# A change to a kernel

A Trainium2 kernel in raw Bass. Each change is traced through the code before it is run; then its result is given, and at the end why.

## The inputs

From the reference program:

~~~python
kernel_name = 'mk_perceiver_d2_seqx_r8_c82c2b'
~~~

The reference program's inputs, by name, type and shape:

~~~text
x: float32 [128, 32, 128]
ctx_768: float32 [128, 257, 96]
L0_xattn_Wq: float32 [128, 1024]
L0_xattn_Wk: float32 [96, 1024]
L0_xattn_Wv: float32 [96, 1024]
L0_xattn_Wo: float32 [1024, 128]
L0_xattn_bo: float32 [128]
L0_attn_Wq: float32 [128, 16, 64]
L0_attn_Wk: float32 [128, 16, 64]
L0_attn_Wv: float32 [128, 16, 64]
L0_attn_Wo: float32 [16, 64, 128]
L0_attn_proj: float32 [64, 64]
L0_attn_W1: float32 [128, 512]
L0_attn_b1: float32 [512]
L0_attn_W2: float32 [512, 128]
L0_attn_b2: float32 [128]
L0_attn_ln1_g: float32 [128]
L0_attn_ln1_b: float32 [128]
L0_attn_ln2_g: float32 [128]
L0_attn_ln2_b: float32 [128]
L0_ffn_gate_w: float32 [8, 128]
L0_ffn_w1: float32 [8, 128, 128]
L0_ffn_b1: float32 [8, 128]
L0_ffn_w2: float32 [8, 128, 128]
L0_ffn_b2: float32 [8, 128]
L0_ffn_w3: float32 [8, 128, 128]
L0_ffn_b3: float32 [8, 128]
L0_ffn_sw1: float32 [256, 128]
L0_ffn_sw2: float32 [256, 128]
L0_ffn_sw3: float32 [128, 256]
L1_xattn_q_w: float32 [128, 128]
L1_xattn_q_b: float32 [128]
L1_xattn_kv_w: float32 [96, 256]
L1_xattn_kv_b: float32 [256]
L1_xattn_proj_w: float32 [128, 128]
L1_xattn_proj_b: float32 [128]
L1_attn_Wq: float32 [128, 128]
L1_attn_Wk: float32 [128, 128]
L1_attn_Wv: float32 [128, 128]
L1_attn_Wo: float32 [128, 128]
L1_attn_bo: float32 [128]
L1_ffn_gate_w: float32 [32, 128]
L1_ffn_expert_gate: float32 [32, 64, 128]
L1_ffn_expert_up: float32 [32, 64, 128]
L1_ffn_expert_down: float32 [32, 128, 64]
L1_ffn_shared_gate_w: float32 [64, 128]
L1_ffn_shared_up_w: float32 [64, 128]
L1_ffn_shared_down_w: float32 [128, 64]
~~~

## The kernel

This version passes the check below. Parts that the changes do not touch are left out, as marked.

~~~python
from contextlib import ExitStack
import numpy as np
import concourse.bass as bass
from concourse import mybir
F32 = mybir.dt.float32
F32R = mybir.dt.float32r
ACT = mybir.ActivationFunctionType
ALU = mybir.AluOpType
AX = mybir.AxisListType
B, N, D = 128, 32, 128
P = 128
T = B * N // P
SEQ = P // N
C, CA = 96, 97
NK = 257
H = 16
HG = 4
DH0 = 64
DH1 = D // H
EPS_LN = 1e-5
# ... lines 21 to 25 left out
def at(ap, t):
    return ap[:, bass.ds(t, 1), :].rearrange("p t n -> p (t n)")
class Chain:
    def __init__(self, eng, sem, per_tile):
        self.eng, self.sem, self.per, self.base, self.n = eng, sem, per_tile, 0, 0
    def tile(self, t):
        self.base, self.n = t * self.per, 0
    def done(self, ins):
        self.n += 1
        ins.then_inc(self.sem, 1)
        self.eng.wait_ge(self.sem, self.base + self.n)
    def end(self):
        assert self.n == self.per, (self.n, self.per)
# ... lines 39 to 41 left out
        sb = lambda n, s: ctx.enter_context(nc.sbuf_tensor(n, s, F32))
        self.x = sb("x", [P, T, D])
        self.stats = sb("stats", [P, T, 6])
        self.mean = sb("mean", [P, T])
# ... lines 46 to 48 left out
        self.rstd = sb("rstd", [P, T])
        self.ident = sb("ident", [P, P])
        self.sems = []
        self.ps = ctx.enter_context(nc.psum_tensor("ps", [P, 8, 512], F32))
    def sem(self, name):
        self.sems.append(self.nc.alloc_semaphore(name))
        return self.sems[-1]
# ... lines 56 to 59 left out
def add_to_x_and_count(nc, k, chain, t, psum, bias, xs=None):
    xt = at(k.x, t)
    chain.done(nc.vector.tensor_tensor(xt, psum, xt, ALU.add))
    chain.done(nc.vector.tensor_tensor(xt, xt, bias, ALU.add))
    nc.vector.nop(nofuse=True)
    return nc.vector.bn_stats(at(k.stats, t), xt)
def rstd_dve(nc, k, dve, ln, eps):
    col = lambda n: k.stats[:, :, n:n + 1].rearrange("p t o -> p (t o)")
    h = k.half
    nc.vector.tensor_tensor(h[:, 0, :], col(1), col(4), ALU.add)
    nc.vector.tensor_tensor(h[:, 1, :], col(1), col(4), ALU.subtract)
    nc.vector.tensor_tensor(h[:, 2, :], col(2), col(5), ALU.add).then_inc(ln, 1)
    dve.wait_ge(ln, 1)
    nc.vector.tensor_scalar(k.mean[:, :], h[:, 0, :], 0.5, None, ALU.mult)
    nc.vector.tensor_tensor(h[:, 3, :], h[:, 1, :], h[:, 1, :], ALU.mult)
    nc.vector.tensor_scalar(h[:, 4, :], h[:, 2, :], 1.0 / D, eps, ALU.mult, ALU.add).then_inc(ln, 1)
    dve.wait_ge(ln, 2)
    nc.vector.scalar_tensor_tensor(k.var_eps[:, :], h[:, 3, :], 0.25, h[:, 4, :], ALU.mult, ALU.add).then_inc(ln, 1)
    dve.wait_ge(ln, 4)
    nc.vector.reciprocal(k.rstd[:, :], k.std[:, :]).then_inc(ln, 1)
    dve.wait_ge(ln, 5)
# ... lines 81 to 83 left out
def normalise(nc, k, out, t):
    return nc.vector.tensor_scalar(out, at(k.x, t), k.mean[:, bass.ds(t, 1)], k.rstd[:, bass.ds(t, 1)],
                                   ALU.subtract, ALU.mult)
def split(nc, dve, hi, lo, src, count, n):
    nc.vector.tensor_copy(hi, src).then_inc(count, 1)
    dve.wait_ge(count, n + 1)
    return nc.vector.tensor_tensor(lo, src, hi.bitcast(F32), ALU.subtract)
# ... lines 91 to 94 left out
def stage_xattn(nc, k, name, w, ctx_t, ctx_k, ctx_l, last_mask, scratch, next_loads,
                x_dram=None, ident=None):
    first = name == "l0"
    with ExitStack() as ctx:
        sb = lambda n, s: ctx.enter_context(nc.sbuf_tensor(f"{name}_{n}", s, F32))
        sem = lambda n: k.sem(f"{name}_{n}")
# ... lines 101 to 103 left out
        bo = sb("bo", [P, D])
        W = sb("W", [B, H, D])
        w_in = sem("w_in")
        ps = k.ps
        with ExitStack() as prep:
            psb = lambda n, s: prep.enter_context(nc.sbuf_tensor(f"{name}_{n}", s, F32))
            psem = lambda n: k.sem(f"{name}_{n}")
            made = psem("made")
            moved = psem("moved")
# ... lines 113 to 122 left out
                hm, qb = psb("hm", [P, H]), psb("qb", [P, 1])
# ... lines 124 to 222 left out
        xn = sb("xn", [P, D])
        xnT = sb("xnT", [P, P])
# ... lines 225 to 227 left out
        den = sb("den", [P, 2, HG])
        rden = sb("rden", [P, 2, HG])
        pT = sb("pT", [P, 2, HG * P])
# ... lines 231 to 236 left out
        S_B, T_B, A_B, O_B = 0, 4, 6, 7
        ln, xn_ok, xt_mm, xt_sb = sem("ln"), sem("xn_ok"), sem("xt_mm"), sem("xt_sb")
        q_mm, q_sb, s_mm, nm_ok = sem("q_mm"), sem("q_sb"), sem("s_mm"), sem("nm_ok")
        exp_ok, norm_ok, t_mm = sem("exp_ok"), sem("norm_ok"), sem("t_mm")
        pt_a, pt_v, o_mm, o_sb = sem("pt_a"), sem("pt_v"), sem("o_mm"), sem("o_sb")
        out_mm, x_ok, steps, last_ok = sem("out_mm"), sem("x_ok"), sem("steps"), sem("last_ok")
# ... lines 243 to 246 left out
        def tiles(eng, tile):
            tile(0, 0, 1, first=True)
            with eng.Fori(0, (T - 4) // 2) as i:
                tile(2 * i + 1, 1, i + 2)
                tile(2 * i + 2, 0, i + 2)
            tile(T - 3, 1, T // 2)
            tile(T - 2, 0, T // 2, x_after=False)
            tile(T - 1, 1, None, x_after=False, last=True)
# ... lines 255 to 280 left out
        def _(pe):
# ... lines 282 to 289 left out
            def scores(b, j, after):
                for hg in range(HG):
                    if after is not None:
                        pe.wait_ge(exp_ok, 4 * after + hg + 1)
                    last_i = nc.tensor.matmul(ps[:, S_B + hg, 0:NK], q1[:, j, hg, b, :],
                                              ctxT[:, j, b * NK:b * NK + NK], start=True, stop=True)
                    if hg % 2:
                        last_i.then_inc(s_mm, 1)
# ... lines 298 to 361 left out
        def _(dve):
# ... lines 363 to 374 left out
            def divide(u, b):
                par = b % 2
                dve.wait_ge(exp_ok, 4 * u + 4)
                chain.done(nc.vector.reciprocal(rden[:, par, :], den[:, par, :]))
                nc.vector.tensor_tensor(last_p[:, HG * b:HG * b + HG], probs[:, par, :, NK - 1], rden[:, par, :],
                                        ALU.mult)
                for hg in range(HG):
                    pr = probs[:, par, hg, 0:NK - 1]
                    last_i = nc.vector.tensor_scalar(pr, pr, rden[:, par, hg:hg + 1], None, ALU.mult)
                last_i.then_inc(norm_ok, 1)
            def residual(t):
                dve.wait_ge(out_mm, t + 1)
                add_to_x_and_count(nc, k, chain, t, ps[:, A_B, 0:D], bo[:, :]).then_inc(x_ok, 1)
# ... lines 388 to 427 left out
        def _(act):
# ... lines 429 to 431 left out
            def exps(u, par):
                for hg in range(HG):
                    if hg % 2 == 0:
                        act.wait_ge(nm_ok, 2 * u + hg // 2 + 1)
                    nc.scalar.activation(probs[:, par, hg, :], ps[:, S_B + hg, 0:NK], ACT.Exp,
                                         bias=nmax[:, par, hg:hg + 1], accum_out=den[:, par, hg:hg + 1]
                                         ).then_inc(exp_ok, 1)
            def tile(t, j, fills, first=False, x_after=True, last=False):
                for b in range(SEQ):
                    u = 4 * t + b
                    if b < SEQ - 1 or not last:
                        exps(u + 1, (b + 1) % 2)
                    act.wait_ge(t_mm, u + 1)
                    nc.scalar.copy(pT[:, 0, :], ps[:, T_B, :]).then_inc(pt_a, 1)
                    act.wait_ge(o_mm, u + 1)
                    nc.scalar.copy(oT[:, j, :, b, :], ps[0:CA, O_B, :].rearrange("c (h n) -> c h n", h=H)
                                   ).then_inc(o_sb, 1)
                    if b == SEQ - 2 and x_after:
                        turned(t + 2)
# ... lines 451 to 459 left out
def performer_weights(nc, ctx, w):
    sizes = {"wqT": [P, H // 2, D], "wkT": [P, H // 2, D], "projT": [P, DH0], "wq": [P, H * DH0], "wk": [P, H * DH0],
# ... lines 462 to 466 left out
    bufs = {n: ctx.enter_context(nc.sbuf_tensor(f"enc_{n}", size, F32)) for n, size in sizes.items()}
    return bufs, [(bufs[n], w[n]) for n in sizes]
def stage_performer(nc, k, bufs):
    HALF = 8 * DH0
    dn = float(DH0) ** -0.25
    with ExitStack() as ctx:
        sb = lambda n, s: ctx.enter_context(nc.sbuf_tensor(f"enc_{n}", s, F32))
        ps = k.ps
# ... lines 475 to 478 left out
        with ExitStack() as att:
            sb = lambda n, s: att.enter_context(nc.sbuf_tensor(f"enc_{n}", s, F32))
            sem = lambda n: k.sem(f"enc_{n}")
            wq, wk, wv, wo, blocks, mask = [bufs[n] for n in ("wq", "wk", "wv", "wo", "blocks", "mask")]
# ... lines 483 to 486 left out
            with ExitStack() as prep:
                psb = lambda n, s: prep.enter_context(nc.sbuf_tensor(f"enc_{n}", s, F32))
# ... lines 489 to 495 left out
                made, moved, ln = psem("made"), psem("moved"), psem("ln_a")
                xn_ok, xt_mm, xt_sb = psem("xn_ok_a"), psem("xt_mm_a"), psem("xt_sb_a")
                d_mm, max_ok, steps, fin = psem("d_mm"), psem("max_ok"), psem("steps_a"), psem("fin")
                block = prep.enter_context(nc.Block())
                @block.tensor
                def _(pe):
# ... lines 502 to 509 left out
                    def turn(g, j):
                        pe.wait_ge(xn_ok, g + 1)
                        for n in range(4):
                            last = nc.tensor.transpose(ps[:, 4 + j, n * P:n * P + P], xn4[:, j, n, :], k.ident[:, :])
                        last.then_inc(xt_mm, 1)
# ... lines 515 to 539 left out
                def _(dve):
# ... lines 541 to 545 left out
                    def normal(g, j):
                        for n in range(4):
                            last = normalise(nc, k, xn4[:, j, n, :], 4 * g + n)
                        last.then_inc(xn_ok, 1)
# ... lines 550 to 587 left out
            xn, xr = sb("xn", [P, D]), sb("xr", [P, D])
            xnT = sb("xnT", [P, P])
# ... lines 590 to 594 left out
            va = sb("va", [P, H, DH0 + 1])
            sm = sb("sm", [P, 4, 512])
            at_sb, atT = sb("at", [P, 1024]), sb("atT", [P, 1024])
            diag, mx, cc = sb("diag", [P, H]), sb("mx", [P, H]), sb("cc", [P, H])
# ... lines 599 to 685 left out
            def _(pe):
# ... lines 687 to 690 left out
                def step(t, front=True, x_after=True):
# ... lines 692 to 710 left out
            def _(act):
# ... lines 712 to 730 left out
                def step(t, fr=True, x_after=True):
                    act.wait_ge(qt_mm, t + 1)
                    nc.scalar.activation(qfT[:, :], both(RA), ACT.Copy, bias=EPS_KERN).then_inc(qt_ok, 1)
                    if fr:
                        for part in range(4):
                            front(t + 1, part)
                    act.wait_ge(at_mm, t + 1)
                    nc.scalar.copy(atT[:, :], both(RB)).then_inc(atT_ok, 1)
                    if fr:
                        front(t + 1, 4)
                    if x_after:
                        x_next(t + 2)
# ... lines 743 to 751 left out
            def _(dve):
# ... lines 753 to 774 left out
                def divide(t, half):
                    dve.wait_ge(o_mm, 2 * t + half + 1)
                    pair = (RB, RA)[half]
                    for par in range(2):
                        src = ps[:, pair + par, 0:260].rearrange("p (n e) -> p n e", e=65)
# ... lines 780 to 782 left out
                    for par in range(2):
                        src = ps[:, pair + par, 0:260].rearrange("p (n e) -> p n e", e=65)
# ... lines 785 to 789 left out
                def residual(t):
                    normalise(nc, k, xr[:, :], t).then_inc(xr_ok, 1)
                    dve.wait_ge(xr_ok, t + 1)
                    dve.wait_ge(wo_mm, t + 1)
                    nc.vector.tensor_tensor(at(res, t), ps[:, RA, 0:D], xr[:, :], ALU.add).then_inc(res_ok, 1)
                    dve.wait_ge(res_ok, t + 2)
                    nc.vector.nop(nofuse=True)
                    nc.vector.bn_stats(at(k.stats, t), at(res, t))
# ... lines 798 to 800 left out
                def step(t, fr=True, x_after=True):
                    if fr:
                        parts(t + 1)
                    mask_s(t, 0)
                    mask_s(t, 1)
                    if fr:
                        front_q(t + 1)
                    if x_after:
                        dve.wait_ge(xt_mm, t + 2)
                        x_norm(t + 2)
                    divide(t, 0)
                    divide(t, 1)
                    residual(t)
# ... lines 814 to 830 left out
        with ExitStack() as net:
# ... lines 832 to 840 left out
            ln, n1, n2, o1_ok = sem("ln"), sem("n1"), sem("n2"), sem("o1_ok")
# ... lines 842 to 845 left out
            def _(pe):
                def turn(t, j):
                    pe.wait_ge(stage_ok, t + 1)
                    nc.tensor.transpose(ps[:, 0, 0:P], staged[:, j, :], k.ident[:, :]).then_inc(tr_mm, 1)
# ... lines 850 to 876 left out
            def _(dve):
# ... lines 878 to 894 left out
                def count(t):
                    dve.wait_ge(y_ok, t + 1)
                    nc.vector.nop(nofuse=True)
                    nc.vector.bn_stats(at(k.stats, t), at(res, t))
# ... lines 899 to 915 left out
            def _(act):
                rstd_act(nc, k, act, ln)
                def turn(t):
                    act.wait_ge(tr_mm, t + 1)
                    nc.scalar.copy(o1T[:, :], ps[:, 0, 0:P]).then_inc(tr_ok, 1)
                def expo(t, j):
                    act.wait_ge(z_ok, t + 1)
                    nc.scalar.activation(ez[:, :], z[:, j, :], ACT.Exp).then_inc(e_ok, 1)
# ... lines 924 to 961 left out
        with ExitStack() as end:
            sem = lambda n: k.sem(f"fin_{n}")
            centred = end.enter_context(nc.sbuf_tensor("fin_centred", [P, 2, D], F32))
            ln, sub, st = sem("ln"), sem("sub"), sem("st")
# ... lines 966 to 970 left out
            def _(dve):
# ... lines 972 to 975 left out
                def add(t, j):
# ... lines 977 to 979 left out
                def count(t):
                    dve.wait_ge(st, t + 1)
                    nc.vector.nop(nofuse=True)
                    nc.vector.bn_stats(at(k.stats, t), at(k.x, t))
# ... lines 984 to 994 left out
def ranked_mask(nc, dve, count, s, gt, eq, lower, mask, n, keep, base):
    shape = [P, T, n, n]
# ... lines 997 to 1008 left out
def router_logits(nc, k, ctx, name, gate, gate_in, n_experts, logits, sb, sem):
    xn, xnT = sb("xn_r", [P, 2, D]), sb("xnT_r", [P, 2, P])
    xn_ok, xt_mm, xt_sb, lg_mm = sem("xn_ok_r"), sem("xt_mm_r"), sem("xt_sb_r"), sem("lg_mm")
    ps = k.ps
# ... lines 1013 to 1035 left out
def stage_moe0(nc, k, w):
    ED = E0 * D
    with ExitStack() as ctx:
        sb = lambda n, s: ctx.enter_context(nc.sbuf_tensor(f"m0_{n}", s, F32))
        ps = k.ps
# ... lines 1041 to 1047 left out
        with ExitStack() as r:
            rsb = lambda n, s: r.enter_context(nc.sbuf_tensor(f"m0_{n}", s, F32))
            rsem = lambda n: k.sem(f"m0_{n}")
            gate, lower = rsb("gate", [P, E0]), rsb("lower", [P, E0, E0])
            lg, mx = rsb("lg", [P, T, E0]), rsb("mx", [P, T])
            gt, eq = rsb("gt", [P, T, E0, E0]), rsb("eq", [P, T, E0, E0])
            g_in, w_in, ln, st, ex = rsem("g_in"), rsem("w_in"), rsem("ln"), rsem("st"), rsem("ex")
# ... lines 1055 to 1097 left out
        with ExitStack() as m:
            sb = lambda n, s: m.enter_context(nc.sbuf_tensor(f"m0_{n}", s, F32))
            sem = lambda n: k.sem(f"m0_{n}")
            xn, xnT = sb("xn", [P, D]), sb("xnT", [P, P])
# ... lines 1102 to 1107 left out
            H1, X3, HT, UP, XT = 0, 2, 4, 6, 7
# ... lines 1109 to 1113 left out
            def _(pe):
                def turn(t):
                    pe.wait_ge(xn_ok, t + 1)
                    nc.tensor.transpose(ps[:, XT, 0:P], xn[:, :], k.ident[:, :]).then_inc(xt_mm, 1)
# ... lines 1118 to 1127 left out
                def step(t, nxt=True):
                    pe.wait_ge(x_ok, t + 1)
# ... lines 1130 to 1137 left out
                    if nxt:
                        pe.wait_ge(xt_sb, t + 2)
# ... lines 1140 to 1156 left out
                pe.wait_ge(xt_sb, 1)
# ... lines 1158 to 1164 left out
            def _(act):
                def turn(t):
                    act.wait_ge(xt_mm, t + 1)
                    nc.scalar.copy(xnT[:, :], ps[:, XT, 0:P]).then_inc(xt_sb, 1)
# ... lines 1169 to 1173 left out
                def step(t, nxt=True):
                    if nxt:
                        turn(t + 1)
                    act.wait_ge(ht_mm, t + 1)
                    nc.scalar.copy(hT[:, :], both(HT)).then_inc(ht_ok, 1)
                    if nxt:
                        silus(t + 1)
                turn(0)
                silus(0)
                with act.Fori(0, T - 1) as t:
                    step(t)
                step(T - 1, nxt=False)
            @block.vector
            def _(dve):
                dve.sem_inc(x_ok, 1)
                dve.sem_inc(y2_ok, 1)
                chain = Chain(dve, steps, 2)
                def weigh(t):
                    dve.wait_ge(h1_mm, t + 1)
                    nc.vector.tensor_tensor(ex(z[:, :]), ex(both(H1)), col(score, t), ALU.mult).then_inc(z_raw, 1)
                    dve.wait_ge(sa_ok, t + 1)
                    nc.vector.tensor_tensor(sh[:, :], ps[:, UP, 2 * P:4 * P], sa[:, :], ALU.mult).then_inc(sh_ok, 1)
                def step(t, nxt=True, nxt2=True):
                    chain.tile(t)
                    xt = at(k.x, t)
                    dve.wait_ge(zo_mm, t + 1)
                    nc.vector.tensor_tensor(xt, ps[:, XT, P:P + D], xt, ALU.add).then_inc(x_ok, 1)
                    dve.wait_ge(x3_mm, t + 1)
                    nc.vector.tensor_tensor(ex(g3[:, :]), ex(both(X3)), col(gain, t), ALU.mult).then_inc(g3_raw, 1)
                    if nxt:
                        weigh(t + 1)
                    if nxt2:
                        dve.wait_ge(xt_mm, t + 2)
                        normalise(nc, k, xn[:, :], t + 2).then_inc(xn_ok, 1)
                    dve.wait_ge(x2_mm, t + 1)
                    nc.vector.tensor_tensor(x2[:, :], both(HT), b2[:, :], ALU.add).then_inc(y2_ok, 1)
                    dve.wait_ge(y2_ok, t + 2)
                    dve.wait_ge(g3_ok, t + 1)
                    chain.done(nc.vector.tensor_tensor(x2[:, :], x2[:, :], g3[:, :], ALU.mult))
                    nc.vector.tensor_reduce(y[:, :], x2[:, :].rearrange("p (e d) -> p d e", e=E0), AX.X,
                                            ALU.add).then_inc(x2_ok, 1)
                    dve.wait_ge(x2_ok, t + 1)
                    chain.done(nc.vector.tensor_tensor(xt, xt, y[:, :], ALU.add))
                    nc.vector.nop(nofuse=True)
                    nc.vector.bn_stats(at(k.stats, t), xt)
                    chain.end()
                normalise(nc, k, xn[:, :], 0).then_inc(xn_ok, 1)
                weigh(0)
                dve.wait_ge(xt_mm, 1)
                normalise(nc, k, xn[:, :], 1).then_inc(xn_ok, 1)
                with dve.Fori(0, T - 2) as t:
                    step(t)
                step(T - 2, nxt2=False)
                step(T - 1, nxt=False, nxt2=False)
            @block.gpsimd
            def _(pool):
                def bias1(t):
                    pool.wait_ge(z_raw, t + 1)
                    nc.gpsimd.tensor_tensor(z[:, :], z[:, :], b1[:, :], ALU.add).then_inc(z_ok, 1)
                def step(t, nxt=True):
                    nc.gpsimd.tensor_tensor(ex(mb3[:, :]), ex(b3[:, :]), col(mask, t), ALU.mult).then_inc(mb3_ok, 1)
                    pool.wait_ge(mb3_ok, t + 1)
                    pool.wait_ge(g3_raw, t + 1)
                    nc.gpsimd.tensor_tensor(g3[:, :], g3[:, :], mb3[:, :], ALU.add).then_inc(g3_ok, 1)
                    pool.wait_ge(g3_ok, t + 1)
                    if nxt:
                        bias1(t + 1)
                bias1(0)
                with pool.Fori(0, T - 1) as t:
# ... lines 1243 to 1250 stand in the diff
    with ExitStack() as ctx:
# ... lines 1252 to 1448 stand in the diff
    NU = len(UNITS)
    COLS = (E1 + 1) * I1
    NPAIR = E1 // 2
    with ExitStack() as ctx:
        sb = lambda n, s: ctx.enter_context(nc.sbuf_tensor(f"m1_{n}", s, F32))
        ps = k.ps
        comb = sb("comb", [P, T, E1 + 1])
        wg, wu, wd = sb("wg", [P, COLS]), sb("wu", [P, COLS]), sb("wd", [P, NPAIR + 1, D])
        wide = ctx.enter_context(nc.sbuf_tensor("m1_wide", [P, 4, E1 * I1], F32R))
        loads = [(wg, w["wg"]), (wu, w["wu"]), (wd, w["wd"])]
        with ExitStack() as r:
            rsb = lambda n, s: r.enter_context(nc.sbuf_tensor(f"m1_{n}", s, F32))
# ... lines 1461 to 1468 left out
            g_in, w_in, ln, st, sg = rsem("g_in"), rsem("w_in"), rsem("ln"), rsem("st"), rsem("sg")
# ... lines 1470 to 1473 left out
            def _(sp):
                sp.dma_start(gate[:, :], w["gate"]).then_inc(g_in, 16)
                sp.dma_start(lower[:, :, :], w["lower"]).then_inc(g_in, 16)
                for dst, src in loads:
                    sp.dma_start(dst[:], src).then_inc(w_in, 16)
# ... lines 1479 to 1485 left out
            def _(act):
                rstd_act(nc, k, act, ln)
# ... lines 1488 to 1491 left out
            def _(dve):
                rstd_dve(nc, k, dve, ln, EPS_LN)
                vector(dve)
                dve.wait_ge(w_in, 16 * len(loads))
                for n, src in enumerate((wg, wu)):
                    split(nc, dve, wide[:, 2 * n, :], wide[:, 2 * n + 1, :], src[:, 0:E1 * I1], halves, n)
# ... lines 1498 to 1500 left out
                nc.vector.tensor_reduce(gs[:, :, :], four, AX.X, ALU.add).then_inc(st, 1)
                dve.wait_ge(st, 1)
                ranked_mask(nc, dve, st, gs, gt[:, :, :, :], eq[:, :, :, :], lower, gm[:, :, :], 8, 4, 1)
                nc.vector.tensor_tensor(four, four, gm[:, :, :, None].to_broadcast([P, T, 8, 4]), ALU.mult).then_inc(st, 1)
# ... lines 1505 to 1514 left out
                nc.vector.scalar_tensor_tensor(rest[:, :, :], rest[:, :, :], 0.0, sc[:, :, :], ALU.is_lt,
                                               ALU.mult).then_inc(st, 1)
                dve.wait_ge(st, 10)
                nc.vector.tensor_reduce(tot[:, :], rest[:, :, :], AX.X, ALU.add).then_inc(st, 1)
# ... lines 1519 to 1521 left out
                nc.vector.reciprocal(tot[:, :], tot[:, :]).then_inc(st, 1)
# ... lines 1523 to 1525 left out
        with ExitStack() as m:
            sb = lambda n, s: m.enter_context(nc.sbuf_tensor(f"m1_{n}", s, F32))
            sem = lambda n: k.sem(f"m1_{n}")
            xn, xnT = sb("xn", [P, D]), sb("xnT", [P, 2, P])
# ... lines 1530 to 1533 left out
            (xn_ok, xt_mm, xt_sb, gu_mm, sg_ok, hh_raw, hh_ok, tr_mm, tr_ok, dn_mm, out_mm, x_ok, steps) = [sem(n) for n in (
                "xn_ok xt_mm xt_sb gu_mm sg_ok hh_raw hh_ok tr_mm tr_ok dn_mm out_mm x_ok steps").split()]
            G_B, T_B, ACC, XT = 0, 4, 6, 7
            block = m.enter_context(nc.Block())
            @block.tensor
            def _(pe):
                def turn(t):
                    pe.wait_ge(xn_ok, t + 1)
                    nc.tensor.transpose(ps[:, XT, 0:P], xn[:, :], k.ident[:, :]).then_inc(xt_mm, 1)
# ... lines 1543 to 1599 left out
            def _(act):
                def turn(t, j):
                    act.wait_ge(xt_mm, t + 1)
                    nc.scalar.copy(xnT[:, j, :], ps[:, XT, 0:P]).then_inc(xt_sb, 1)
# ... lines 1604 to 1607 left out
                def moved(g, j, v):
                    par = (NU * j + g) % 2
                    p, n = (P, 512) if UNITS[g] > 1 else (I1, P)
                    act.wait_ge(tr_mm, v + 1)
                    nc.scalar.copy(hT[0:p, par, 0:n], ps[0:p, T_B + par, 0:n]).then_inc(tr_ok, 1)
                def tile(t, j, last=False):
                    for g in range(NU):
                        v = NU * t + g
                        if g < NU - 1:
                            silu(g + 1, j, v + 1)
                        elif not last:
                            silu(0, 1 - j, v + 1)
                        if g == 1 and not last:
                            turn(t + 1, 1 - j)
                        moved(g, j, v)
# ... lines 1623 to 1630 left out
            def _(dve):
                def weights(t, j):
                    nc.vector.tensor_scalar(comb_t[:, j, :], at(comb, t), 1.0, None, ALU.mult)
                def up(g, j, v):
                    par, n = (NU * j + g) % 2, UNITS[g] * I1
                    dve.wait_ge(sg_ok, v + 1)
                    nc.vector.tensor_tensor(hh[:, par, 0:n], ps[:, G_B + 2 * par + 1, 0:n], sg[:, par, 0:n],
                                            ALU.mult).then_inc(hh_raw, 1)
                def parts(t, j):
                    dve.wait_ge(xt_sb, t + 1)
                    split(nc, dve, xh[:, j, :], xl[:, j, :], xnT[:, j, :], xh_ok, t).then_inc(xs_ok, 1)
                def out(t):
                    dve.wait_ge(dn_mm, NU * t + NU)
                    nc.vector.tensor_tensor(at(k.x, t), ps[:, ACC, 0:D], at(k.x, t), ALU.add).then_inc(x_ok, 1)
                def tile(t, j, first=False, last=False, last2=False):
                    for g in range(NU):
# ... lines 1647 to 1657 left out
                        if g == 2 and not last and not last2:
                            dve.wait_ge(xt_mm, t + 2)
                            normalise(nc, k, xn[:, :], t + 2).then_inc(xn_ok, 1)
                normalise(nc, k, xn[:, :], 0).then_inc(xn_ok, 1)
# ... lines 1662 to 1664 left out
                dve.wait_ge(xt_mm, 1)
                normalise(nc, k, xn[:, :], 1).then_inc(xn_ok, 1)
# ... lines 1667 to 1675 left out
            def _(pool):
                def weigh(g, j, v):
# ... lines 1678 to 1680 left out
                    nc.gpsimd.tensor_tensor(h, h, comb_t[:, j, EG * g:EG * g + n, None].to_broadcast([P, n, I1]),
                                            ALU.mult).then_inc(hh_ok, 1)
# ... lines 1683 to 1694 left out
def program(nc, d, out, scratch):
    with ExitStack() as ctx:
        k = Core(nc, ctx)
        with ExitStack() as layer0:
            enc, enc_loads = performer_weights(nc, layer0, {n[2:]: a for n, a in d.items() if n.startswith("e_")})
            stage_xattn(nc, k, "l0", {n[3:]: a for n, a in d.items() if n.startswith("a0_")},
                        d["ctx_t"], d["ctx_k"], d["ctx_l"], d["last_mask"], scratch, enc_loads, d["x"], d["ident"])
# ... lines 1702 to 1711 left out
def layout(v):
    f = np.float32
    rows = lambda a, n=P: np.broadcast_to(np.asarray(a), (n, np.asarray(a).shape[-1]))
    x = np.asarray(v["x"]).reshape(B * N, D)
    c = np.asarray(v["ctx_768"])
    ca = np.concatenate([c, np.ones((B, NK, 1), f)], axis=2).reshape(T, SEQ, NK, CA)
# ... lines 1718 to 1720 left out
    last_mask = np.tile(np.repeat(np.eye(2 * SEQ, SEQ, dtype=f), HG, axis=0), (HG, 1))
    pad = lambda a: np.concatenate([a, np.zeros((a.shape[0], 1), f)], axis=1)
    two = lambda a: a.reshape(H // 2, P, a.shape[1]).transpose(1, 0, 2)
    d = {"x": x, "ident": np.eye(P, dtype=f), "ctx_t": ctx_t, "ctx_k": ctx_k, "ctx_l": ctx_l,
# ... lines 1725 to 1730 left out
    kv = np.concatenate([np.asarray(v["L1_xattn_kv_w"]), np.asarray(v["L1_xattn_kv_b"])[None]], axis=0).T
# ... lines 1732 to 1734 left out
    d["a1_head_mask"] = np.repeat(np.eye(H, dtype=f), DH1, axis=0)
# ... lines 1736 to 1738 left out
    same = lambda n, size: np.repeat(np.repeat(np.eye(n, dtype=f), size, 0), size, 1)
# ... lines 1740 to 1744 left out
    d["e_mask"] = same(SEQ, N)
# ... lines 1746 to 1748 left out
    d["e_rows"] = np.stack([rows(v[n]) for n in ("L0_attn_ln1_g", "L0_attn_ln1_b", "L0_attn_b2", "L0_attn_ln2_g",
                                                 "L0_attn_ln2_b")], axis=1)
# ... lines 1751 to 1755 left out
        d["m_" + n] = rows(np.asarray(v["L0_ffn_" + n]).reshape(-1))
    d["m_gate"], d["m_lower"] = np.asarray(v["L0_ffn_gate_w"]).T, lower
    d["m_sw12"] = np.concatenate([np.asarray(v["L0_ffn_sw1"]), np.asarray(v["L0_ffn_sw2"])]).T
    d["m_sw3"] = np.asarray(v["L0_ffn_sw3"]).T.reshape(2, P, D).transpose(1, 0, 2)
    for n in "qkvo":
        d["s_w" + n] = np.asarray(v["L1_attn_W" + n]).T
    d["s_bo"] = rows(v["L1_attn_bo"])
    start = 2.0 ** (-2.0 ** (-(np.log2(H) - 3)))
# ... lines 1764 to 1770 stand in the diff
    d["g_wu"] = both("L1_ffn_expert_up", "L1_ffn_shared_up_w")
    wd = np.zeros(((E1 + 2) * I1, D), f)
    wd[:E1 * I1] = np.asarray(v["L1_ffn_expert_down"]).transpose(0, 2, 1).reshape(E1 * I1, D)
    wd[E1 * I1:(E1 + 1) * I1] = np.asarray(v["L1_ffn_shared_down_w"]).T
    d["g_wd"] = wd.reshape(E1 // 2 + 1, P, D).transpose(1, 0, 2)
    return {n: np.ascontiguousarray(a) for n, a in d.items()}
def kernel(**inputs):
    import concourse.bacc as bacc
# ... lines 1779 to 1781 left out
    aps = {n: nc.dram_tensor(f"in_{n}", a.shape, mybir.dt.from_np(a.dtype), kind="ExternalInput").ap()
           for n, a in arrays.items()}
    out = nc.dram_tensor("out_x", (B * N, D), F32, kind="ExternalOutput").ap()
# ... lines 1785 to 1787 left out
    return r.results[0]["out_x"].reshape(B, N, D)
~~~

## The check

Each version is built for the chip and then run in the instruction-level simulator with its race detector on. The run must end, and the outputs must be finite and agree with the reference within bounds. A version can fail by a data race, a semaphore race, a deadlock, NaN or inf, wrong values, a read of memory that it has not written, or a refusal by the build. The simulator fills memory that was never written with NaN and refuses most reads of bytes that still belong to an earlier tile.

## Change 1, to the kernel above

~~~diff
--- before.py
+++ after.py
@@ -1243,8 +1243,7 @@
                     step(t)
                 step(T - 1, nxt=False)
 def alibi_weights(nc, ctx, w):
-    sizes = [(n, [P, D]) for n in ("wq", "wk", "wv", "wo", "bo")] + [
-        ("alibi", [P, H, N]), ("hm", [P, H]), ("bm", [P, SEQ])]
+    sizes = [(n, [P, D]) for n in ("wq", "wk", "wv", "wo", "bo")] + [("alibi", [P, H, N]), ("hm4", [P, HG])]
     bufs = [ctx.enter_context(nc.sbuf_tensor(f"al_{n}", size, F32)) for n, size in sizes]
     return bufs, [(b, w[n]) for b, (n, size) in zip(bufs, sizes)]
 def stage_alibi(nc, k, bufs):
@@ -1252,197 +1251,190 @@
         sb = lambda n, s: ctx.enter_context(nc.sbuf_tensor(f"al_{n}", s, F32))
         sem = lambda n: k.sem(f"al_{n}")
         ps = k.ps
-        wq, wk, wv, wo, bo, alibi, hm, bm = bufs
-        xn, xnT = sb("xn", [P, D]), sb("xnT", [P, P])
-        qT = sb("qT", [P, P])
-        vbd = sb("vbd", [P, 2, H * (D + DH1)])
-        kbd = sb("kbd", [P, SEQ, H, N])
-        e, pT = sb("e", [P, H, N]), sb("pT", [P, H, N])
-        pbd = sb("pbd", [P, 2, H, SEQ, N])
-        mx, den, rec = sb("mx", [P, H]), sb("den", [P, H]), sb("rec", [P, H])
+        wq, wk, wv, wo, bo, alibi, hm4 = bufs
+        DA = DH1 + 1
+        wqs = sb("wqs", [P, D])
+        shift = sb("shift", [P, T])
+        xn, xnT = sb("xn", [P, D]), sb("xnT", [P, 2, P])
+        kq = sb("kq", [P, 2, P])
+        kbd = sb("kbd", [P, SEQ, HG, N])
+        va = sb("va", [P, 2, H, DA])
+        e, pT = sb("e", [P, H, N]), sb("pT", [P, 2, H, N])
+        mx, rec = sb("mx", [P, H]), sb("rec", [P, H])
+        o = sb("o", [P, H, DH1])
         aT = sb("aT", [P, P])
-        zero_ok = sem("zero_ok")
-        (ln, xn_ok, xt_mm, xt_sb, kq_mm, v_mm, k_ok, q_ok, v_ok, s_mm, sub_ok, exp_ok, pt_ok, pbd_ok, o_mm, at_ok,
-         wo_mm, x_ok, steps, steps_x) = [sem(n) for n in (
-             "ln xn_ok xt_mm xt_sb kq_mm v_mm k_ok q_ok v_ok s_mm sub_ok exp_ok pt_ok pbd_ok o_mm at_ok "
-             "wo_mm x_ok steps steps_x").split()]
-        XT, K_B, Q_B, S_B, O_B, WO, V_B = range(7)
+        (ln, set_ok, xn_ok, xt_mm, xt_sb, kq_mm, kq_ok, v_mm, v_ok, kbd_ok, bo_ok, s_mm, mx_ok, sub_ok, exp_ok, pt_ok,
+         o_mm, rec_ok, o_ok, at_mm, at_ok, wo_mm, x_ok) = [sem(n) for n in (
+             "ln set_ok xn_ok xt_mm xt_sb kq_mm kq_ok v_mm v_ok kbd_ok bo_ok s_mm mx_ok sub_ok exp_ok pt_ok "
+             "o_mm rec_ok o_ok at_mm at_ok wo_mm x_ok").split()]
+        S_B, KQ_B, V_B, O_B, X_B = 0, 4, 5, 6, 7
+        A_AT, W_AT = P, 2 * P
+        by_head = lambda ap: ap.rearrange("p (g f) n -> p g f n", g=HG)
+        s_all = ps[:, S_B:S_B + HG, 0:HG * N].rearrange("p g (f n) -> p g f n", f=HG)
         block = ctx.enter_context(nc.Block())
-        def tiles(eng, step):
-            step(0, 0, first=True)
-            with eng.Fori(0, (T - 4) // 2) as i:
-                for j in (1, 0):
-                    step(2 * i + 2 - j, j)
-            step(T - 3, 1, nxt3=False)
-            step(T - 2, 0, nxt2=False, nxt3=False)
-            step(T - 1, 1, nxt=False, nxt2=False, nxt3=False)
+        def steps(step):
+            everything = lambda d: True
+            def within(t):
+                return lambda d: 0 <= t + d < T
+            for t in range(-3, 2):
+                step(t, t % 2, within(t))
+            return everything, within
+        def run(eng, step):
+            everything, within = steps(step)
+            with eng.Fori(0, (T - 6) // 2) as i:
+                step(2 * i + 2, 0, everything)
+                step(2 * i + 3, 1, everything)
+            for t in range(T - 4, T + 1):
+                step(t, t % 2, within(t))
         @block.tensor
         def _(pe):
-            def turn(t):
-                pe.wait_ge(xn_ok, t + 1)
-                nc.tensor.transpose(ps[:, XT, 0:P], xn[:, :], k.ident[:, :]).then_inc(xt_mm, 1)
-            def keys_queries(t):
+            def scores(t):
+                pe.wait_ge(sub_ok, t + 1)
+                pe.nop(nofuse=True)
+                for hg in range(HG):
+                    r = N * hg
+                    for b in range(SEQ):
+                        nc.tensor.matmul(ps[N * b:N * b + N, S_B + hg, 0:HG * N], k.ident[r:r + N, r:r + N],
+                                         alibi[r:r + N, HG * hg:HG * hg + HG, :], start=True, stop=False)
+                pe.wait_ge(kbd_ok, t + 1)
+                pe.nop(nofuse=True)
+                for hg in range(HG):
+                    r = N * hg
+                    for b in range(SEQ):
+                        last = nc.tensor.matmul(ps[N * b:N * b + N, S_B + hg, 0:HG * N], kq[r:r + N, 1, N * b:N * b + N],
+                                                kbd[r:r + N, b, :, :], start=False, stop=True)
+                last.then_inc(s_mm, 1)
+            def keys_queries(t, j):
                 pe.wait_ge(xt_sb, t + 1)
-                nc.tensor.matmul(ps[:, K_B, 0:P], wk[:, :], xnT[:, :], start=True, stop=True)
-                nc.tensor.matmul(ps[:, Q_B, 0:P], wq[:, :], xnT[:, :], start=True, stop=True).then_inc(kq_mm, 1)
-            def value(t):
-                nc.tensor.matmul(ps[:, V_B, 0:P], xnT[:, :], wv[:, :], start=True, stop=True).then_inc(v_mm, 1)
-            def scores(t):
-                pe.wait_ge(q_ok, t + 1)
-                pe.wait_ge(k_ok, t + 1)
-                for b in range(SEQ):
-                    last = nc.tensor.matmul(ps[N * b:N * b + N, S_B, :], qT[:, N * b:N * b + N],
-                                            kbd[:, b, :, :], start=True, stop=True)
-                last.then_inc(s_mm, 1)
+                nc.tensor.matmul(ps[:, KQ_B, 0:P], wk[:, :], xnT[:, j, :], start=True, stop=True)
+                nc.tensor.matmul(ps[:, KQ_B, P:2 * P], wqs[:, :], xnT[:, j, :], start=True, stop=True).then_inc(kq_mm, 1)
+            def value(t, j):
+                pe.wait_ge(v_ok, t + 1)
+                nc.tensor.matmul(ps[:, V_B, 0:P], xnT[:, j, :], wv[:, :], start=True, stop=True).then_inc(v_mm, 1)
             def values(t, j):
-                pe.wait_ge(pbd_ok, t + 2)
-                pe.wait_ge(v_ok, t + 1)
-                blocks = vbd[:, j, 0:H * D].rearrange("p (h c) -> p h c", h=H)
+                pe.wait_ge(pt_ok, t + 1)
+                pe.wait_ge(v_ok, t + 2)
+                pe.nop(nofuse=True)
                 for h in range(H):
-                    last = nc.tensor.matmul(ps[:, O_B, 0:P], blocks[:, h, :],
-                                            pbd[:, j, h, :, :].rearrange("p b n -> p (b n)"),
-                                            start=h == 0, stop=h == H - 1)
+                    for b in range(SEQ):
+                        r = N * b
+                        last = nc.tensor.matmul(ps[r:r + N, O_B, DA * h:DA * h + DA], pT[r:r + N, j, h, :],
+                                                va[r:r + N, j, h, :], start=True, stop=True)
                 last.then_inc(o_mm, 1)
-            def out(t):
-                pe.wait_ge(at_ok, t + 1)
-                pe.wait_ge(x_ok, t + 1)
-                nc.tensor.matmul(ps[:, WO, 0:D], aT[:, :], wo[:, :], start=True, stop=True).then_inc(wo_mm, 1)
-            def step(t, j, first=False, nxt=True, nxt2=True, nxt3=True):
-                if nxt:
-                    pe.wait_ge(sub_ok, 2 * t + 2)
+            def step(t, j, has):
+                if has(1):
                     scores(t + 1)
-                if nxt2:
-                    keys_queries(t + 2)
-                if not first:
-                    out(t - 1)
-                values(t, j)
-                if nxt2:
-                    pe.wait_ge(v_ok, t + 2)
-                    value(t + 2)
-                if nxt3:
-                    turn(t + 3)
-            pe.sem_inc(o_mm, 2)
-            turn(0)
-            keys_queries(0)
-            value(0)
-            turn(1)
-            scores(0)
-            keys_queries(1)
-            pe.wait_ge(v_ok, 1)
-            value(1)
-            turn(2)
-            tiles(pe, step)
-            out(T - 1)
+                if has(-1):
+                    pe.wait_ge(o_ok, t)
+                    pe.wait_ge(x_ok, t)
+                    nc.tensor.transpose(ps[:, X_B, A_AT:A_AT + P], o[:, :, :].rearrange("p h d -> p (h d)"),
+                                        k.ident[:, :]).then_inc(at_mm, 1)
+                if has(3):
+                    pe.wait_ge(xn_ok, t + 4)
+                    nc.tensor.transpose(ps[:, X_B, 0:P], xn[:, :], k.ident[:, :]).then_inc(xt_mm, 1)
+                if has(2):
+                    keys_queries(t + 2, j)
+                    value(t + 2, j)
+                if has(-1):
+                    pe.wait_ge(at_ok, t)
+                    if has(3):
+                        pe.wait_ge(xt_sb, t + 4)
+                    nc.tensor.matmul(ps[:, X_B, W_AT:W_AT + D], aT[:, :], wo[:, :], start=True, stop=True).then_inc(wo_mm, 1)
+                if has(0):
+                    values(t, j)
+            pe.wait_ge(set_ok, 3)
+            run(pe, step)
         @block.scalar
         def _(act):
+            def normal(t):
+                nc.scalar.activation(xn[:, :], at(k.x, t), ACT.Identity, bias=shift[:, bass.ds(t, 1)],
+                                     scale=k.rstd[:, bass.ds(t, 1)]).then_inc(xn_ok, 1)
+            def step(t, j, has):
+                if has(3):
+                    act.wait_ge(xt_mm, t + 4)
+                if has(-1):
+                    act.wait_ge(at_mm, t)
+                    nc.scalar.copy(aT[:, :], ps[:, X_B, A_AT:A_AT + P]).then_inc(at_ok, 1)
+                if has(3):
+                    nc.scalar.copy(xnT[:, 1 - j, :], ps[:, X_B, 0:P]).then_inc(xt_sb, 1)
+                if has(1):
+                    act.wait_ge(v_mm, t + 2)
+                    nc.scalar.copy(va[:, 1 - j, :, 0:DH1],
+                                   ps[:, V_B, 0:P].rearrange("p (h d) -> p h d", h=H)).then_inc(v_ok, 1)
+                if has(2):
+                    act.wait_ge(kq_mm, t + 3)
+                    nc.scalar.copy(kq[:, :, :], ps[:, KQ_B, 0:2 * P].rearrange("p (a q) -> p a q", a=2)).then_inc(kq_ok, 1)
+                if has(1):
+                    act.wait_ge(sub_ok, t + 2)
+                    nc.scalar.activation(e[:, :, :], e[:, :, :], ACT.Exp).then_inc(exp_ok, 1)
+                if has(4):
+                    normal(t + 4)
+            act.sem_inc(v_ok, 1)
             rstd_act(nc, k, act, ln)
-            def turn(t):
-                act.wait_ge(xt_mm, t + 1)
-                nc.scalar.copy(xnT[:, :], ps[:, XT, 0:P]).then_inc(xt_sb, 1)
-            def query(t):
-                act.wait_ge(kq_mm, t + 1)
-                nc.scalar.mul(qT[:, :], ps[:, Q_B, 0:P], DH1 ** -0.5).then_inc(q_ok, 1)
-            def value(t, j):
-                act.wait_ge(v_mm, t + 1)
-                nc.scalar.copy(vbd[:, j, :].rearrange("p (h c) -> p h c", h=H)[:, :, 0:DH1],
-                               ps[:, V_B, 0:P].rearrange("p (h d) -> p h d", h=H)).then_inc(v_ok, 1)
-            def expo(t):
-                act.wait_ge(sub_ok, 2 * t + 2)
-                nc.scalar.activation(e[:, :, :], e[:, :, :], ACT.Exp).then_inc(exp_ok, 1)
-            def moved(t):
-                act.wait_ge(o_mm, t + 3)
-                nc.scalar.copy(aT[:, :], ps[:, O_B, 0:P]).then_inc(at_ok, 1)
-            def step(t, j, first=False, nxt=True, nxt2=True, nxt3=True):
-                if nxt2:
-                    query(t + 2)
-                if not first:
-                    moved(t - 1)
-                if nxt:
-                    expo(t + 1)
-                if nxt2:
-                    value(t + 2, j)
-                if nxt3:
-                    turn(t + 3)
-            turn(0)
-            query(0)
-            act.wait_ge(zero_ok, 1)
-            value(0, 0)
-            turn(1)
-            query(1)
-            expo(0)
-            value(1, 1)
-            turn(2)
-            tiles(act, step)
-            moved(T - 1)
+            act.wait_ge(set_ok, 3)
+            normal(0)
+            run(act, step)
         @block.vector
         def _(dve):
+            nc.vector.memset(va[:, :, :, DH1:DA], 1.0).then_inc(set_ok, 1)
+            nc.vector.tensor_scalar(wqs[:, :], wq[:, :], DH1 ** -0.5, None, ALU.mult).then_inc(set_ok, 1)
+            rstd_dve(nc, k, dve, ln, EPS_LN)
+            nc.vector.scalar_tensor_tensor(shift[:, :], k.mean[:, :], -1.0, k.rstd[:, :], ALU.mult,
+                                           ALU.mult).then_inc(set_ok, 1)
+            def exponents(t):
+                dve.wait_ge(s_mm, t + 1)
+                nc.vector.tensor_reduce(by_head(mx[:, :, None])[:, :, :, 0], s_all, AX.X, ALU.max).then_inc(mx_ok, 1)
+                dve.wait_ge(mx_ok, t + 1)
+                dve.wait_ge(pt_ok, t)
+                nc.vector.tensor_tensor(by_head(e[:, :, :]), s_all,
+                                        by_head(mx[:, :, None]).to_broadcast([P, HG, HG, N]),
+                                        ALU.subtract).then_inc(sub_ok, 1)
+            def residual(t):
+                dve.wait_ge(bo_ok, t + 1)
+                dve.wait_ge(wo_mm, t + 1)
+                xt = at(k.x, t)
+                nc.vector.tensor_tensor(xt, ps[:, X_B, W_AT:W_AT + D], xt, ALU.add).then_inc(x_ok, 1)
+            def turn(t, j):
+                dve.wait_ge(exp_ok, t + 1)
+                nc.vector.transpose(pT[:, j, :, :].rearrange("p h n -> p (h n)"),
+                                    e[:, :, :].rearrange("p h n -> p (h n)")).then_inc(pt_ok, 1)
+            def count(t):
+                dve.wait_ge(x_ok, t + 2)
+                nc.vector.nop(nofuse=True)
+                nc.vector.bn_stats(at(k.stats, t), at(k.x, t))
+            def divide(t):
+                dve.wait_ge(o_mm, t + 1)
+                src = ps[:, O_B, 0:H * DA].rearrange("p (h d) -> p h d", h=H)
+                nc.vector.reciprocal(rec[:, :, None], src[:, :, DH1:DA]).then_inc(rec_ok, 1)
+                dve.wait_ge(rec_ok, t + 1)
+                nc.vector.tensor_tensor(o[:, :, :], src[:, :, 0:DH1], rec[:, :, None].to_broadcast([P, H, DH1]),
+                                        ALU.mult).then_inc(o_ok, 1)
+            def step(t, j, has):
+                if has(1):
+                    exponents(t + 1)
+                if has(-1):
+                    residual(t - 1)
+                if has(1):
+                    turn(t + 1, 1 - j)
+                if has(-1):
+                    count(t - 1)
+                if has(0):
+                    divide(t)
+            dve.sem_inc(sub_ok, 1)
             dve.sem_inc(x_ok, 1)
-            nc.vector.memset(vbd[:, :, :], 0.0).then_inc(zero_ok, 1)
-            rstd_dve(nc, k, dve, ln, EPS_LN)
-            soft, outs = Chain(dve, steps, 4), Chain(dve, steps_x, 2)
-            hk = [P, H, N]
-            def keys(t):
-                dve.wait_ge(kq_mm, t + 1)
-                shape = [P, SEQ, H, N]
-                nc.vector.tensor_tensor(kbd[:, :, :, :], ps[:, K_B, 0:P].rearrange("p (b n) -> p b n", b=SEQ)[
-                    :, :, None, :].to_broadcast(shape), hm[:, None, :, None].to_broadcast(shape), ALU.mult).then_inc(k_ok, 1)
-            def exponents(t):
-                soft.tile(t)
-                dve.wait_ge(s_mm, t + 1)
-                nc.vector.tensor_tensor(e[:, :, :], ps[:, S_B, :].rearrange("p (h n) -> p h n", h=H), alibi[:, :, :],
-                                        ALU.add).then_inc(sub_ok, 1)
-                dve.wait_ge(sub_ok, 2 * t + 1)
-                soft.done(nc.vector.tensor_reduce(mx[:, :], e[:, :, :], AX.X, ALU.max))
-                nc.vector.tensor_tensor(e[:, :, :], e[:, :, :], mx[:, :, None].to_broadcast(hk),
-                                        ALU.subtract).then_inc(sub_ok, 1)
-            def spread(t, j):
-                dve.wait_ge(exp_ok, t + 1)
-                soft.done(nc.vector.tensor_reduce(den[:, :], e[:, :, :], AX.X, ALU.add))
-                soft.done(nc.vector.reciprocal(rec[:, :], den[:, :]))
-                soft.done(nc.vector.tensor_tensor(e[:, :, :], e[:, :, :], rec[:, :, None].to_broadcast(hk), ALU.mult))
-                dve.wait_ge(pbd_ok, t + 1)
-                nc.vector.transpose(pT[:, :, :].rearrange("p h n -> p (h n)"),
-                                    e[:, :, :].rearrange("p h n -> p (h n)")).then_inc(pt_ok, 1)
-                soft.end()
-            def residual(t):
-                outs.tile(t)
-                dve.wait_ge(wo_mm, t + 1)
-                add_to_x_and_count(nc, k, outs, t, ps[:, WO, 0:D], bo[:, :]).then_inc(x_ok, 1)
-            def step(t, j, first=False, nxt=True, nxt2=True, nxt3=True):
-                if nxt:
-                    dve.wait_ge(pt_ok, t + 1)
-                    exponents(t + 1)
-                if nxt2:
-                    keys(t + 2)
-                if nxt3:
-                    dve.wait_ge(xt_mm, t + 3)
-                    normalise(nc, k, xn[:, :], t + 3).then_inc(xn_ok, 1)
-                if nxt:
-                    spread(t + 1, 1 - j)
-                if not first:
-                    residual(t - 1)
-            normalise(nc, k, xn[:, :], 0).then_inc(xn_ok, 1)
-            dve.wait_ge(xt_mm, 1)
-            normalise(nc, k, xn[:, :], 1).then_inc(xn_ok, 1)
-            keys(0)
-            dve.wait_ge(xt_mm, 2)
-            normalise(nc, k, xn[:, :], 2).then_inc(xn_ok, 1)
-            exponents(0)
-            keys(1)
-            spread(0, 0)
-            tiles(dve, step)
-            residual(T - 1)
+            run(dve, step)
         @block.gpsimd
         def _(pool):
-            pool.sem_inc(pbd_ok, 1)
-            shape = [P, H, SEQ, N]
-            with pool.Fori(0, T // 2) as i:
-                for j in range(2):
-                    t = 2 * i + j
-                    pool.wait_ge(pt_ok, t + 1)
-                    pool.wait_ge(o_mm, t + 1)
-                    nc.gpsimd.tensor_tensor(pbd[:, j, :, :, :], pT[:, :, None, :].to_broadcast(shape),
-                                            bm[:, None, :, None].to_broadcast(shape), ALU.mult).then_inc(pbd_ok, 1)
+            def step(t, j, has):
+                if has(2):
+                    pool.wait_ge(kq_ok, t + 3)
+                    shape = [P, SEQ, HG, N]
+                    nc.gpsimd.tensor_tensor(kbd[:, :, :, :], kq[:, 0, :].rearrange("p (b n) -> p b n", b=SEQ)[
+                        :, :, None, :].to_broadcast(shape), hm4[:, None, :, None].to_broadcast(shape),
+                        ALU.mult).then_inc(kbd_ok, 1)
+                    xt = at(k.x, t + 2)
+                    nc.gpsimd.tensor_tensor(xt, xt, bo[:, :], ALU.add).then_inc(bo_ok, 1)
+            run(pool, step)
 def stage_moe1(nc, k, w):
     EG = 8
     UNITS = [8, 8, 8, 8, 1]
@@ -1764,7 +1756,7 @@
     slopes = np.array([start * start ** i for i in range(H)], f)
     rel = np.abs(np.arange(N)[None, :] - np.arange(N)[:, None]).astype(f)
     d["s_alibi"] = np.tile(-slopes[None, :, None] * rel[:, None, :], (SEQ, 1, 1))
-    d["s_hm"], d["s_bm"] = d["a1_head_mask"], np.repeat(np.eye(SEQ, dtype=f), N, axis=0)
+    d["s_hm4"] = np.tile(np.repeat(np.eye(HG, dtype=f), DH1, axis=0), (HG, 1))
     both = lambda e, sh: np.concatenate([np.asarray(v[e]).reshape(E1 * I1, D), np.asarray(v[sh])]).T
     d["g_gate"], d["g_lower"] = np.asarray(v["L1_ffn_gate_w"]).T, lower
     d["g_wg"] = both("L1_ffn_expert_gate", "L1_ffn_shared_gate_w")
~~~

### Trace

1. Diff in order.
 - `alibi_weights`: `hm` and `bm` go, `hm4` [P, HG] comes.
 - `stage_alibi` buffers: new `wqs`, `shift`, `kq`, `va`, `o`; `xnT` and `pT` doubled; `kbd` shrinks; `vbd`, `pbd`, `qT`, `den` go.
 - Semaphores are renamed. Banks: S_B 0-3, KQ_B 4, V_B 5, O_B 6, X_B 7 (columns 0, 128, 256).
 - `steps`/`run`: steps -3..T with a `has(d)` guard.
 - PE: `scores` as 32x32 tiles with alibi accumulated, `keys_queries`, `value`, `values`, transposes, output matmul.
 - ACT: `normal`, copies, Exp in place on `e`.
 - DVE: setup, `exponents`, `residual`, `turn`, `count`, `divide`.
 - Pool: `kbd` and the `bo` add.
 - `layout`: `s_hm4` replaces `s_hm` and `s_bm`.

2. Weights. `hm4` is `np.tile(np.repeat(np.eye(HG), DH1, axis=0), (HG, 1))`, shape [128, 4], with row d selecting f = (d // 8) % 4. Within row group hg that is head 4*hg + f, as `kbd[r:r + N, b, :, :]` needs. The names match between `sizes`, the unpacking and `layout`. The stage's buffers shrink (`vbd` and `pbd` alone were about 33 KiB per partition), so space closes.

3. Loop. T = 32. Prologue t = -3..1; Fori runs (32-6)//2 = 13 trips, t = 2..27; the tail is 28..32. The sequence has no gap, and parities agree. At t = 27, `has(4)` touches tile 31, which is in range.

4. Do `scores` accumulate safely? For hg, rows 32*hg feed bank hg only, so each row tile owns one bank. Column tiles b take separate quadrants. `start=True` on the identity matmul clears one bank and quadrant, and `start=False` later adds `kq`·`kbd` there. The Trainium skill's PSUM page makes the zero region the bank times the written quadrants, so no other group's bits are lost. In KQ_B the two groups are single matmuls, and clearing bits leaves data.

5. KQ path. Can `keys_queries(t+2)` overwrite KQ_B before ACT copied tile t+1? PE first runs `scores(t+1)`, waiting `kbd_ok >= t+2`, which Pool raises after `kq_ok >= t+2`, that is, after that copy. ACT's next `kq` write waits `kq_mm >= t+3`, raised behind `scores(t+1)` on PE, whose matmuls complete in program order. `kbd` inherits the same chain.

6. X_B. In step t PE transposes `o` after `x_ok >= t`, transposes `xn`, then waits `at_ok >= t` and `xt_sb >= t+4` before the output matmul. ACT waits for both transposes before either copy. DVE's read of W for t-1 raises `x_ok` to t+1, which the next step awaits. At t = 1 the `o` transpose follows `kbd_ok >= 3`, which follows ACT's `kq` copy in step 0, itself after the `xnT` copy. The bank is handed over each time.

7. `va` and V_B. `v_ok` starts at 1; the copy of tile u raises it to u + 2. `value(t+2)` waits t+3 (copy of t+1 done), and `values(t)` waits t+2 (copy of t done). The overwrite of `va[:, 1 - j]` in step t follows `xt_mm >= t+4`, or `at_mm >= t` in the tail, both behind `values(t-1)` on PE. Closed.

8. `values` puts row tiles b into O_B, each in quadrant b. The skill records collisions for different row tiles in one bank and quadrant, and quotes vendor text that forbids one bank at the same time. These quadrants differ, so this stays a doubt and not a finding.

9. Setup. `normal(0)` and PE wait `set_ok >= 3`, covering the ones in `va`, `wqs` and `shift`. `shift` = -mean·rstd follows the wait on `ln` 5. `xn = x·rstd + shift` is right. The Pool `bo` add on tile t+2 follows `kq_ok >= t+3`, after the normalise read of that tile; `residual` waits `bo_ok`.

10. Now `sub_ok`. DVE runs `dve.sem_inc(sub_ok, 1)` before `run`, and `exponents(u)` ends with one `.then_inc(sub_ok, 1)` on the subtract that writes `e`. After `exponents(u)` the value is u + 2: 2 after tile 0, 3 after tile 1. `scores(u)` waits `u + 1`, which means `exponents(u - 1)` is done; this fits the initial credit.

11. Does the Exp see its own tile? ACT in step t handles tile t+1 and has `act.wait_ge(sub_ok, t + 2)`, then Exp on `e[:, :, :]` in place. `exponents(t+1)` brings the count to t + 3, so t + 2 is met by `exponents(t)`. By comparison `count(t)` waits `x_ok >= t + 2` under the same one-credit scheme. At t = -1 the wait is `sub_ok >= 1`, met by the credit alone. At t = 10 it is 12, given by `exponents(10)`, while Exp is for tile 11. At t = 30 it is 32, given by `exponents(30)`, for tile 31.

12. Could another wait on ACT cover it? In step -1 ACT also waits `xt_mm >= 3`, `v_mm >= 1`, `kq_mm >= 2`. All are PE increments. PE before `keys_queries(1)` has run `scores(0)`, whose waits are `sub_ok >= 1` and `kbd_ok >= 1`. So ACT knows that `scores(0)` finished, but nothing from DVE after `s_mm`. In a middle step the latest DVE facts that PE holds are `sub_ok >= t+2`, `o_ok >= t` and `x_ok >= t`; `o_ok >= t` is `divide(t-1)` in DVE step t-1. `exponents(t+1)` is the first work of DVE step t. Its subtract is not implied.

13. The consequence: DVE does a reduce over 512 PSUM elements, a wait, then a subtract writing `e`; ACT does three copies and then reads and writes the same `e`. Both start near the end of `scores`. DVE's subtract waits only `mx_ok` and `pt_ok >= t+1`, neither tied to ACT's Exp of this tile. DVE write and ACT read-write of `e` are unordered on every tile. `turn` waits `exp_ok`, which is raised anyway, so nothing hangs.

14. Weighing. The certain fault is the missing order between the subtract into `e` and the Exp on `e`, from tile 0 on. A race detector should name it as a data race. If ACT came first, `e` at tile 0 might be unwritten, giving a read fault or NaN instead; wrong values come after that. The row-tile doubt over O_B would fall under the same heading. The forecast is a data race.

Verdict before the run: it fails with a data race (chance of passing: 4 in 100).

### Result

The version failed with a data race.

~~~text
RaceCondition: Single-core race (core 0)
READ(al_e) without proper synchronization with prior op WRITE(al_e) which is DVE instruction #4443, but this READ is only synchronized with DVE instructions through #4441.
Prior Instruction I-7723 : DVE TensorTensor wait:S[al_pt_ok]>=0 out=[dt.float32@al_e_set:[[512, 128], [1, 512]]] in=[dt.float32@ps_set:[[4096, 128], [512, 4], [1, 128]], dt.float32@al_mx_set:[[16, 128], [1, 16], [0, 32]]] op=AluOpType.subtract  update:S[al_sub_ok]++1
Current Instruction I-7583 : ACT Activation wait:S[al_sub_ok]>=1 out=[dt.float32@al_e_set:[[512, 128], [1, 512]]] in=[dt.float32@al_e_set:[[512, 128], [1, 512]], 0, 1, 0] func=ActivationFunctionType.Exp  update:S[al_exp_ok]++1
~~~

## Trying a fix

Step 11 already found this fault: DVE #4443 is the subtract into `al_e` that raises `al_sub_ok`, while the ACT Exp waits only for `al_sub_ok` >= 1, which the initial credit meets. Tile t+1 needs t + 3.

~~~diff
--- before.py
+++ after.py
@@ -1366,5 +1366,5 @@
                     nc.scalar.copy(kq[:, :, :], ps[:, KQ_B, 0:2 * P].rearrange("p (a q) -> p a q", a=2)).then_inc(kq_ok, 1)
                 if has(1):
-                    act.wait_ge(sub_ok, t + 2)
+                    act.wait_ge(sub_ok, t + 3)
                     nc.scalar.activation(e[:, :, :], e[:, :, :], ACT.Exp).then_inc(exp_ok, 1)
                 if has(4):
~~~

With t + 3, Exp of tile t+1 follows that tile's subtract. No cycle appears: the subtract needs `scores(t + 1)` and `turn(t)`, both fed by ACT's earlier steps. The last wait, at t = 30, is 33, and the final count is 1 + 32 = 33. The next increment follows `turn`, hence the Exp. The remaining risk is a fault hidden so far, such as the row tiles sharing O_B or a left-out line. Chance of passing: 86 in 100.

The patched version passed the check.

The run confirms that the order between the subtract and the Exp was the one fault the check met; the patched version was not run on a chip. The patch cures it and gives up the overlap that was the race. Dropping `dve.sem_inc(sub_ok, 1)` and letting `scores(t)` wait for `t` would also make ACT's `t + 2` right, but no run tested that. The pass does not settle the doubt over O_B.

## Why change 1 failed

Unless another wait, an explicit drain or a draining barrier already orders it, a consumer on another engine must wait for the count that its own producer's increment brings, credit included. The rule comes from the code's count; the Trainium skill's architecture page adds that engines run in parallel and synchronise only through semaphores, so a chip would be harmed too: the Exp could read `e` before or during the subtract. Before the change `sub_ok` had no credit, and `expo(t)` waited `2 * t + 2`, its own tile's second increment.

The trace in hindsight. Step 11 decided it, with step 12 ruling out cover from the other waits.

Step 13 is false where it says "ACT does three copies" while speaking of every tile: three holds at t = -1, t = 0 and t = 29. The steps t = 1 to 28 have four (`aT`, `xnT`, `va`, `kq`), and t = 30, for tile 31, has two (`aT`, `va`). The finding does not depend on this.

Step 8's doubt, row tiles b writing `O_B` in different quadrants, stands unchanged in the patched version. The check does not object there, but that settles nothing about a chip. Step 14's outcomes of an unwritten read, NaN or wrong values did not come first, and no run tested them apart.

To carry over. When a semaphore starts with a credit and several engines wait on it, recount each wait against the increment it needs: here a waiter for the previous tile takes u + 1, and the consumer of the same tile takes u + 2.
